# A change to a kernel

A Trainium2 kernel in Tile. Each change is traced through the code before it is run; then its result is given, and at the end why.

## The inputs

From the reference program:

~~~python
kernel_name = 'mk_flamingo_gated_d4_seqx_r4_766c80'
~~~

The reference program's inputs, by name, type and shape:

~~~text
x: float32 [4, 512, 512]
ctx_1024: float32 [4, 512, 256]
fside_BxSx2_0: float32 [4, 512, 2]
g_xattn: float32 [4]
g_ffn: float32 [4]
L0_xattn_Wq: float32 [512, 512]
L0_xattn_bq: float32 [512]
L0_xattn_Wk: float32 [256, 512]
L0_xattn_bk: float32 [512]
L0_xattn_Wv: float32 [256, 512]
L0_xattn_bv: float32 [512]
L0_xattn_Wkv_dca: float32 [256, 1024]
L0_xattn_bkv_dca: float32 [1024]
L0_xattn_qn_w: float32 [32]
L0_xattn_qn_b: float32 [32]
L0_xattn_kn_w: float32 [32]
L0_xattn_kn_b: float32 [32]
L0_xattn_kn_dca_w: float32 [32]
L0_xattn_kn_dca_b: float32 [32]
L0_xattn_Wo: float32 [512, 512]
L0_xattn_bo: float32 [512]
L0_ffn_up_weight: float32 [2048, 512]
L0_ffn_down_weight: float32 [512, 2048]
L0_ffn_up_scale: float32 [2048]
L0_ffn_down_scale: float32 [512]
L0_ffn_output_scale: float32 [1]
L1_xattn_Wq: float32 [128, 256]
L1_xattn_bq: float32 [128]
L1_xattn_Wk: float32 [128, 256]
L1_xattn_bk: float32 [128]
L1_ffn_weight: int8 [512, 512]
L1_ffn_w_scale: float32 [512, 1]
L1_ffn_bias: float32 [512]
L2_xattn_in_proj_w: float32 [512, 256]
L2_xattn_conv_w: float32 [512, 4]
L2_xattn_conv_b: float32 [512]
L2_xattn_x_proj_w: float32 [48, 512]
L2_xattn_dt_proj_w: float32 [512, 16]
L2_xattn_dt_proj_b: float32 [512]
L2_xattn_A_log: float32 [512, 16]
L2_xattn_D: float32 [512]
L2_ffn_gate_w: float32 [8, 512]
L2_ffn_w_gate: float32 [8, 512, 352]
L2_ffn_w_up: float32 [8, 512, 352]
L2_ffn_w_down: float32 [8, 352, 512]
L3_xattn_Wq: float32 [512, 512]
L3_xattn_Wkv: float32 [256, 1024]
L3_xattn_Wout: float32 [512, 512]
L3_xattn_bout: float32 [512]
L3_ffn_Wsh_up: float32 [2, 512, 256]
L3_ffn_Wsh_down: float32 [2, 256, 512]
L3_ffn_Wrt_up: float32 [16, 512, 256]
L3_ffn_Wrt_down: float32 [16, 256, 512]
L3_ffn_W_router: float32 [512, 16]
~~~

## The kernel

This version passes the check below. Parts that the changes do not touch are left out, as marked.

~~~python
import math
from contextlib import ExitStack, contextmanager
import concourse.bass as bass
import concourse.tile as tile
from concourse import mybir
from concourse.masks import make_identity
from concourse._compat import with_exitstack
F32 = mybir.dt.float32
BF16 = mybir.dt.bfloat16
F16 = mybir.dt.float16
I8 = mybir.dt.int8
I32 = mybir.dt.int32
U32 = mybir.dt.uint32
AF = mybir.ActivationFunctionType
ALU = mybir.AluOpType
AX = mybir.AxisListType
P = 128
NB = 4
S = 512
D = 512
DC = D // P
TB = S // P
NT = NB * TB
CTX = 256
CC = CTX // P
class Behind:
    def __init__(self):
        self.waiting = []
    def __call__(self, f, *args, more=False):
        if not more:
            self.end()
        self.waiting.append((f, args))
# ... lines 33 to 36 left out
class Net:
    def __init__(self, ctx, tc, a):
        self.nc, self.tc, self.a = tc.nc, tc, a
        self.last = None
        nc = self.nc
        self.const = ctx.enter_context(tc.tile_pool(name="const", bufs=1))
        self.dp = ctx.enter_context(
            tc.tile_pool(name="rows", bufs=1, space=bass.MemoryType.DRAM)
        )
        self.gx = self.const.tile([P, 4], F32, name="gx")
        self.gf = self.const.tile([P, 4], F32, name="gf")
# ... lines 48 to 50 left out
        for b in range(NB):
            for t in range(b * TB, (b + 1) * TB):
                xt = self.const.tile([P, D], F32, name=f"x_{t}")
                nc.scalar.dma_start(xt, a["x"][t * P : (t + 1) * P, :])
                self.x.append(xt)
        self.ident = self.const.tile([P, P], F32, name="ident")
        make_identity(nc, self.ident)
        self.tri = self.const.tile([P, P], F32, name="tri")
        nc.gpsimd.memset(self.tri, 1.0)
        nc.gpsimd.affine_select(
            out=self.tri, in_=self.tri, pattern=[[1, P]], compare_op=ALU.is_gt, fill=0.0,
            base=0, channel_multiplier=-1,
# ... lines 63 to 72 stand in the diff
        for e in (1e-5, 1e-6):
            t = self.const.tile([P, 1], F32, name=f"eps{len(self.eps)}")
            nc.gpsimd.memset(t, e)
            self.eps[e] = t
        nc.scalar.activation(self.gx, self.gx, AF.Tanh)
        nc.scalar.activation(self.gf, self.gf, AF.Tanh)
    @contextmanager
    def pools(self, **bufs):
        with ExitStack() as stack:
            for name, n in bufs.items():
                space = {"space": bass.MemoryType.PSUM} if name[0:2] == "ps" else {}
# ... lines 84 to 100 stand in the diff
            t, self.a["ctxT"][:, b * S : (b + 1) * S].rearrange("(c p) n -> p c n", p=P)
        )
        return t
    def w(self, name):
        return self.wp.tile([P, 2048], F32, tag="w", name=name)
    def u(self, name):
        return self.up.tile([P, 2048], F32, tag="u", name=name)
    def t(self, name):
        return self.tp.tile([P, 512], F32, tag="t", name=name)
    def s(self, name, n, key=None, dtype=F32):
        return self.sp.tile([P, n], dtype, tag=key or name, name=name)
    def mm(self, name):
        return self.ps1.tile([P, 512], F32, tag="mm", name=name)
    def sc(self, name):
        return self.ps2.tile([P, 2, 512], F32, tag="sc", name=name)
    def bcast(self, name, src):
        t = self.bp.tile([P, 512], F32, tag="bc", name=name)
        self.nc.sync.dma_start(t, src.partition_broadcast(P))
        return t
    def evict(self, i, out, in_):
        if i % 2:
# ... lines 122 to 128 stand in the diff
        mv = mv.rearrange("p (t k) -> p t k", k=2)
        for i, x in enumerate(tiles):
            st = self.s(f"st_{name}_{i}", 6, "st")
# ... lines 132 to 139 stand in the diff
        mv, rs = self.lnstats(name, tiles)
        outs = []
        for i, x in enumerate(tiles):
            xl = out[:, i, :] if out is not None else self.t(f"xl_{name}_{i}")
            nc.vector.tensor_scalar(
                xl, x, mv[:, i, 0:1], rs[:, i : i + 1], op0=ALU.subtract, op1=ALU.mult
# ... lines 146 to 154 stand in the diff
            for i in range(TB):
                nc.tensor.transpose(
                    pt[:, i * P : (i + 1) * P], xl[i][:, c * P : (c + 1) * P], self.ident
                )
            self.evict(c, xT[:, c, :], pt)
        return xT
    def transposed(self, name, src, dst, i=0, tied=False):
        pt = self.mm(f"ptr_{name}")
        for c in range(4):
            ins = self.nc.tensor.transpose(
                pt[:, c * P : (c + 1) * P], src[:, c * P : (c + 1) * P], self.ident
            ).ins
            if tied:
                self.tie(ins)
        self.evict(i, dst, pt.rearrange("p (c n) -> p c n", c=4))
    def chain(self, out, pairs, tied=False):
        for i, (l, r) in enumerate(pairs):
            ins = self.nc.tensor.matmul(
                out, lhsT=l, rhs=r, start=(i == 0), stop=(i == len(pairs) - 1)
            ).ins
            if tied:
                self.tie(ins)
    def tie(self, ins):
        if self.last is not None:
            self.tc.add_manual_dep(
                ins, self.last.name,
                mybir.DependencyInfo(mybir.DependencyClass.NoSync, mybir.DependencyReason.DATA),
                reason="order of products",
            )
        self.last = ins
    def together(self, products, after=()):
        tc = self.tc
        for i, (out, l, r, flags) in enumerate(products):
            with ExitStack() as stack:
                if i:
                    stack.enter_context(tc.high_priority())
                ins = self.nc.tensor.matmul(out, lhsT=l, rhs=r, **flags).ins
            self.tie(ins)
            for other in after if i == 0 else ():
                tc.add_manual_dep(
                    ins, other.name,
                    mybir.DependencyInfo(mybir.DependencyClass.Sync, mybir.DependencyReason.DATA),
                    reason="start together",
                )
    def s0(self):
        nc, a = self.nc, self.a
        H, HD, M, ND = 16, 32, 496, 16
# ... lines 202 to 206 left out
        wo = self.w("s0_wo").rearrange("p (c n) -> p c n", c=DC)
# ... lines 208 to 215 left out
        bo = self.bcast("s0_bo", a["s0_bo"])
# ... lines 217 to 254 left out
        def squares(name, src, va, rows=P):
# ... lines 256 to 258 left out
        def normed(name, v, va, rows=P):
# ... lines 260 to 264 left out
        stats, made = {}, {}
# ... lines 266 to 296 left out
            def turned(k, y, dst, wi):
                pt = self.sc(f"s0_pt{k}_{b}_{y}").rearrange("p i (g n) -> p i g n", g=4)
                for i in range(2):
                    for g in range(4):
                        lo = (2 * y + i) * 512 + g * P
                        nc.tensor.transpose(pt[:, i, g, :], room[k][:, lo : lo + P], self.ident)
                for i in range(2):
                    lo = (2 * y + i) * P
                    nc.scalar.activation(
                        dst[:, :, lo : lo + P], pt[:, i], AF.Identity,
                        scale=nw[:, wi : wi + 1], bias=nw[:, wi + 1 : wi + 2],
                    )
            def xT(y):
                if y == 0:
                    mv, rs = stats[b]
                    room["xl"] = []
                    for i, x in enumerate(xs):
                        xl = self.t(f"s0_xl_{b}_{i}")
                        nc.vector.tensor_scalar(
                            xl, x, mv[:, i, 0:1], rs[:, i : i + 1], op0=ALU.subtract, op1=ALU.mult
                        )
                        room["xl"].append(xl)
                    room["xT"] = self.u(f"s0_xT_{b}").rearrange("p (c n) -> p c n", c=DC)
                pt = self.sc(f"s0_ptx_{b}_{y}")
                for i in range(2):
                    for t in range(TB):
                        nc.tensor.transpose(
                            pt[:, i, t * P : (t + 1) * P],
                            room["xl"][t][:, (2 * y + i) * P : (2 * y + i + 1) * P],
                            self.ident,
                        )
                self.evict(y, room["xT"][:, 2 * y : 2 * y + 2, :], pt)
# ... lines 329 to 462 left out
                pt = self.ps2.tile([P, TB * P], BF16, tag="sc", name=f"s0_ptm_{b}_{g}")
# ... lines 464 to 501 left out
        behind, later = Behind(), Behind()
# ... lines 503 to 553 left out
        def flush(what):
            last, what.waiting = what.waiting, []
# ... lines 556 to 563 left out
        for _ in range(LEAD):
            parts, freed, after = next(beside)
            self.together(parts, freed)
            after()
        for b in range(NB):
# ... lines 569 to 572 left out
            for g in range(4):
                for k in range(TB):
                    n = min(P, M - k * P)
                    prs = [None, None]
                    for i in (1, 0):
                        pl = self.ps4.tile([P, 2, S], F32, tag="pl", name=f"pl_s0_{b}_{g}_{k}_{i}")
                        parts, less = [], []
                        for j in (2 * i, 2 * i + 1):
                            rows = slice(32 * j, 32 * (j + 1))
                            out = pl[0:n, j % 2, :]
                            parts.append((
                                out, kT[rows, g, k * P : k * P + n], qT[rows, g, :],
                                dict(start=True, stop=False),
                            ))
                            less.append((
                                out, ones16[rows, 0:n], maxT[b, g][rows, :],
                                dict(start=False, stop=True),
                            ))
                        more, freed, after = next(beside, None) or ([], [], None)
                        self.together(parts + more, freed)
                        self.together(less)
                        prs[i] = self.up.tile(
                            [P, 2, S], F32, tag="pr", name=f"pr_s0_{b}_{g}_{k}_{i}", bufs=4
                        )
                        nc.scalar.activation(prs[i][0:n], pl[0:n], AF.Exp)
                        if after:
                            after()
                        flush((later, behind)[i])
                        if i == 1:
                            behind(weigh, b, g, k, prs, more=True)
                        slot += 1
# ... lines 604 to 611 stand in the diff
    def residual(self, t, r, gate):
        return self.nc.vector.scalar_tensor_tensor(
            self.x[t], r, gate, self.x[t], op0=ALU.mult, op1=ALU.add
        )
    def s1(self, states, aside):
# ... lines 617 to 619 left out
        for c in range(DC):
# ... lines 621 to 623 left out
            wu.append(t)
        wd = []
        for c in range(4):
# ... lines 627 to 632 left out
            wd.append(v)
# ... lines 634 to 644 left out
        def down(i, f2, hT):
            if f2 == 0:
                accs[i] = [self.mm(f"s1_acc_{i}_{t}") for t in range(HT)]
            for j in range(2):
                f = 2 * f2 + j
                for t in range(HT):
                    ins = nc.tensor.matmul(
                        accs[i][t],
                        lhsT=hT[:, j, t * P : (t + 1) * P],
                        rhs=wd[f // 4][:, f % 4, :],
                        start=(f == 0),
                        stop=(f == FC - 1),
                    ).ins
                    self.tie(ins)
            if f2 == FC // 2 - 1:
                for t in range(HT):
                    r = self.t(f"s1_r_{i}_{t}")
                    nc.vector.tensor_tensor(r, accs[i][t], ds, op=ALU.mult)
                    self.residual(i * HT + t, r, self.gf[:, 0:1])
# ... lines 664 to 731 left out
        MAGIC = 1.5 * 2.0**23
# ... lines 733 to 737 left out
        bias = self.bcast("s3_bias", a["s3_bias"])
# ... lines 739 to 757 left out
                pt = self.ps1.tile([P, 512], BF16, tag="mm", name=f"s3_pt_{b}_{t}")
# ... lines 759 to 772 left out
    def states(self):
# ... lines 774 to 796 left out
        rows = [
            {k: self.dp.tile([n, S], F32, name=f"s4_{k}_{b}") for k, n in names} for b in range(NB)
        ]
# ... lines 800 to 885 left out
        for piece in pieces(0):
# ... lines 887 to 906 left out
        waiting, done, rest = None, None, None
        for b in range(NB):
            todo = pieces(b + 1) if b + 1 < NB else []
            for e in range(EC):
                dl, du = (row(k, b, e) for k in ("dl", "du"))
                y = self.psb.tile([P, 2, S], F32, tag="y", name=f"s4_y_{b}_{e}")
                for n in range(0, N, 2):
# ... lines 914 to 920 left out
                    if done:
                        rest = channels_done(*done)
                        done = None
                    if n == 6:
                        u = row("u", b, e)
                    if n == N - 2:
                        done = b, e, u, y
                    if todo and n % 6 == 2:
                        todo.pop(0)()
                    yield
        summed(*waiting)
        channels_done(*done)()
    def s4(self, aside):
        nc = self.nc
        EC = DC
        for b in range(NB):
# ... lines 937 to 941 left out
            self.ln(f"s4_{b}", self.x[b * TB : (b + 1) * TB], out=g)
            nc.scalar.activation(g4, g4, AF.Silu)
            for e in range(EC):
                nc.vector.tensor_tensor(g[:, e, :], g[:, e, :], y[:, e, :], op=ALU.mult)
            for t in range(TB):
                pt = self.mm(f"s4_pt_{b}_{t}")
                for e in range(EC):
                    nc.tensor.transpose(
# ... lines 950 to 960 stand in the diff
                self.chain(
                    pr[:, t * E : (t + 1) * E],
                    [
                        (xT[:, c, (t % TB) * P : (t % TB + 1) * P], wr[:, c, :])
                        for c in range(DC)
                    ],
                )
        three = lambda v: v.rearrange("p (t e) -> p t e", e=E)
        wide = lambda v: v.unsqueeze(2).to_broadcast([P, NT, E])
        down = self.const.tile([P, E], F32, name=f"{name}_down")
        for e in range(E):
            nc.gpsimd.memset(down[:, e : e + 1], float(E - e))
        down = down.unsqueeze(1).to_broadcast([P, NT, E])
        big = lambda k: self.sp.tile([P, NT * E], F32, tag=f"top_{k}", name=f"{name}_{k}", bufs=1)
        row = lambda k: self.sp.tile([P, NT], F32, tag=f"row_{k}", name=f"{name}_{k}", bufs=1)
        p, q = three(big("p")), three(big("q"))
        m = row("m")
        nc.vector.tensor_reduce(m, three(pr[:, 0 : NT * E]), axis=AX.X, op=ALU.max, negate=True)
        nc.vector.tensor_tensor(p, three(pr[:, 0 : NT * E]), wide(m), op=ALU.add)
        nc.scalar.activation(p, p, AF.Exp)
        nc.vector.tensor_reduce(m, p, axis=AX.X, op=ALU.add)
        nc.vector.reciprocal(m, m)
        nc.vector.tensor_tensor(p, p, wide(m), op=ALU.mult)
        hots, tops = [], []
        for i in range(2):
            top = self.const.tile([P, NT], F32, name=f"{name}_top{i}")
            nc.vector.tensor_reduce(top, p, axis=AX.X, op=ALU.max)
            nc.vector.tensor_tensor(q, p, wide(top), op=ALU.is_equal)
            nc.vector.tensor_tensor(q, q, down, op=ALU.mult)
            nc.vector.tensor_reduce(m, q, axis=AX.X, op=ALU.max)
            hot = three(big(f"hot{i}"))
            nc.vector.tensor_tensor(hot, q, wide(m), op=ALU.is_equal)
            if i == 0:
                nc.vector.scalar_tensor_tensor(p, hot, -2.0, p, op0=ALU.mult, op1=ALU.add)
            hots.append(hot)
            tops.append(top)
        return hots, tops, m, wide
# ... lines 998 to 1002 left out
    def places(self, name, hots, E):
        nc = self.nc
        blocks = self.sorted[name][0]
        MAGIC = 1.5 * 2.0**23
        t3 = lambda v: v.rearrange("p (t e) -> p t e", e=E)
        tmp = lambda k, n: self.sp.tile([P, n], F32, tag=f"pl_{k}", name=f"{name}_{k}", bufs=1)
        room = self.u(f"{name}_room")
        hot, keep, cnt, upto = (room[:, 256 * k : 256 * k + NT * E] for k in range(4))
        nc.vector.tensor_tensor(t3(hot), hots[0], hots[1], op=ALU.add)
        before = self.mm(f"{name}_before")[:, 0 : NT * E]
        inside = self.mm(f"{name}_inside")[:, 0 : NT * E]
        nc.tensor.matmul(before, lhsT=self.tri, rhs=hot, start=True, stop=True)
# ... lines 1015 to 1021 left out
        nc.vector.tensor_tensor_scan(upto, keep, cnt, 0.0, op0=ALU.mult, op1=ALU.add)
# ... lines 1023 to 1026 left out
        nc.vector.tensor_scalar(nb, nb, MAGIC, None, op0=ALU.add)
        nc.vector.tensor_scalar(nb, nb, -MAGIC, None, op0=ALU.add)
        end = tmp("end", E)
        nc.vector.tensor_tensor_scan(
            end, self.ones[:, 0:E], nb, 0.0, op0=ALU.mult, op1=ALU.add
        )
        js = tmp("js", blocks)
        nc.gpsimd.iota(
            js, pattern=[[1, blocks]], base=0, channel_multiplier=0,
            allow_small_or_imprecise_dtypes=True,
        )
        le = room[:, 1024 : 1024 + blocks * E].rearrange("p (j e) -> p j e", e=E)
        nc.vector.tensor_tensor(
            le,
            end.unsqueeze(1).to_broadcast([P, blocks, E]),
            js.unsqueeze(2).to_broadcast([P, blocks, E]),
            op=ALU.is_le,
        )
        of = tmp("of", blocks)
        nc.vector.tensor_reduce(of, le, axis=AX.X, op=ALU.add)
        ofi = self.sp.tile([P, blocks], I32, tag="pl_ofi", name=f"{name}_ofi", bufs=1)
        nc.vector.tensor_scalar(ofi, of, float(E - 1), None, op0=ALU.min)
        nc.vector.tensor_tensor(nb, end, nb, op=ALU.subtract)
        nc.vector.tensor_scalar(nb, nb, float(P), None, op0=ALU.mult)
        nc.vector.tensor_tensor(upto, upto, cnt, op=ALU.subtract)
        nc.vector.tensor_tensor(
            u3, u3, nb.unsqueeze(2).to_broadcast([P, E, NT]), op=ALU.add
        )
# ... lines 1055 to 1147 stand in the diff
            wg, wu = (
                w[:, k * DC * I : (k + 1) * DC * I].rearrange("p (c n) -> p c n", c=DC)
                for k in range(2)
            )
            wd = w[:, 8 * I :].rearrange("p (c n) -> p c n", c=3)
            nc.sync.dma_start(wg, a["s5_wg"][one].rearrange("e (c p) n -> p (e c) n", p=P))
            nc.sync.dma_start(wu, a["s5_wu"][one].rearrange("e (c p) n -> p (e c) n", p=P))
            nc.sync.dma_start(
                wd[:, 0:2, :], a["s5_wd"][one, 0 : 2 * P].rearrange("e (c p) n -> p (e c) n", p=P)
            )
            nc.sync.dma_start(
                wd[0 : I - 2 * P, 2:3, :], a["s5_wd"][one, 2 * P : I].rearrange("e p n -> p e n")
            )
            pg = self.sc(f"pg_s5_{j}")
            for i, ww in enumerate((wg, wu)):
                for k, (lo, n) in enumerate(parts):
                    self.chain(
                        pg[0:n, i, k * P : (k + 1) * P],
                        [(ww[:, c, lo : lo + n], xT[:, c, :]) for c in range(DC)],
                        tied=True,
                    )
            g = self.t(f"g_s5_{j}")
            last = parts[2][1]
            for rows, cols in ((P, slice(0, 2 * P)), (last, slice(2 * P, 3 * P))):
                nc.scalar.activation(g[0:rows, cols], pg[0:rows, 0, cols], AF.Silu)
                nc.vector.tensor_tensor(
                    g[0:rows, cols], g[0:rows, cols], pg[0:rows, 1, cols], op=ALU.mult
                )
            return g, wd
        def down(j, got):
            g, wd = got
            po = self.mm(f"s5_po_{j}")
            self.chain(
                po, [(g[0:n, k * P : (k + 1) * P], wd[0:n, k, :]) for k, (_, n) in enumerate(parts)],
# ... lines 1182 to 1189 stand in the diff
        x = ps.rearrange("p (m h k) -> p m h k", m=2, h=H)
        cos, sin = (v[:, t, :].unsqueeze(1).to_broadcast([P, H, 8]) for v in self.trig)
        for i in range(2):
            tmp = self.t(f"rt_{name}_{i}")[:, 0 : H * 8].rearrange("p (h k) -> p h k", h=H)
            dst = out[:, :, 8 * i : 8 * i + 8]
            nc.vector.tensor_tensor(tmp, x[:, 1, :, :], (sin, cos)[i], op=ALU.mult)
            nc.vector.tensor_tensor(dst, x[:, 0, :, :], (cos, sin)[i], op=ALU.mult)
            nc.vector.tensor_tensor(dst, dst, tmp, op=(ALU.subtract, ALU.add)[i])
    def padded(self, name, n, fill):
        rooms = [
            self.rp.tile([P, 32, 32], F32, tag=f"r{i}", name=f"{name}_r{i}", bufs=1)
            for i in range(n)
        ]
        for r in rooms:
            self.nc.gpsimd.memset(r[:, :, 16:32], 0.0)
            if fill:
                self.nc.gpsimd.memset(r[:, :, 16:17], fill)
        return rooms
    def headsT(self, name, r, put):
        v = r.rearrange("p (g h) k -> p g (h k)", g=8)
        pt = self.sc(f"pt_{name}")
# ... lines 1211 to 1215 left out
        put(pt)
    VW = 32 * 17 + 15
    def keys(self):
        nc, a = self.nc, self.a
        H, HD, VW = 32, 16, self.VW
        pos = self.const.tile([P, NT, 2], F32, name="s6_pos")
        nc.sync.dma_start(pos, a["pos"].rearrange("(t p) k -> p t k", p=P))
        fr = self.const.tile([P, 4], F32, name="s6_fr")
# ... lines 1224 to 1228 left out
        MAGIC = 1.5 * 2.0**23
# ... lines 1230 to 1264 left out
        last = None
# ... lines 1266 to 1294 left out
    def s6(self):
        nc, a = self.nc, self.a
        H, HD, VW = 32, 16, self.VW
        wq = self.w("s6_wq").rearrange("p (c n) -> p c n", c=DC)
        wo = self.w("s6_wo").rearrange("p (c n) -> p c n", c=DC)
        nc.sync.dma_start(wq, a["s6_wq"].rearrange("(c p) n -> p c n", p=P))
        bo = self.bcast("s6_bo", a["s6_bo"])
# ... lines 1302 to 1306 left out
        made, stats = {}, {}
# ... lines 1308 to 1313 left out
        def pieces(b):
            kT, qT = halves("kT", b), halves("qT", b)
            va = self.vp.tile([P, TB, VW], F32, tag="v", name=f"s6_v_{b}")
            made[b] = kT, qT, va
            for y in range(2):
                nc.sync.dma_start(kT[y], self.k6[b][:, 4 * y : 4 * y + 4, :])
            nc.sync.dma_start(va, self.v6[b].rearrange("(k p) n -> p k n", p=P))
            xs = self.x[b * TB : (b + 1) * TB]
            room = {}
            cols = lambda k: slice(k * P, (k + 1) * P)
            def xT(y):
                if y == 0:
                    mv, rs = stats[b]
                    room["xl"] = []
                    for i, x in enumerate(xs):
                        xl = self.t(f"s6_xl_{b}_{i}")
                        nc.vector.tensor_scalar(
                            xl, x, mv[:, i, 0:1], rs[:, i : i + 1], op0=ALU.subtract, op1=ALU.mult
                        )
                        room["xl"].append(xl)
                    room["xT"] = self.up.tile([P, DC, S], F32, tag="xT", name=f"s6_xT_{b}")
                pt = self.sc(f"s6_ptx_{b}_{y}")
                for i in range(2):
                    for t in range(TB):
                        nc.tensor.transpose(
                            pt[:, i, cols(t)], room["xl"][t][:, cols(2 * y + i)], self.ident
# ... lines 1340 to 1348 stand in the diff
                        nc.scalar.copy(
# ... lines 1350 to 1356 stand in the diff
                    out.append(lambda t=t: queryT(t - 1))
            return out + [lambda: None, lambda: queryT(TB - 1)]
        def maxima():
            freed = []
            def turn(b, g):
                qT = made[b][1][g // 4]
                pt = self.mm(f"s6_ptm_{b}_{g}")
# ... lines 1364 to 1371 left out
            for b in range(NB):
                kT, qT = made[b][0:2]
                for g in range(8):
                    for t in range(TB):
                        for y in range(2):
# ... lines 1377 to 1379 left out
                            ps = self.sc(f"ps_s6_{b}_{g}_{t}_{y}")
                            parts = []
                            for i in range(2):
                                rows = slice(32 * (2 * y + i), 32 * (2 * y + i + 1))
# ... lines 1384 to 1389 left out
                            def after(ps=ps, dst=top[g % 2][:, t, 2 * y : 2 * y + 2, 16:17]):
                                with self.tc.high_priority():
                                    i = nc.vector.tensor_reduce(
                                        dst, ps, axis=AX.X, op=ALU.max, negate=True
# ... lines 1394 to 1398 left out
        behind, later = Behind(), Behind()
        avs, o4s = {}, {}
        def flush(what):
            last, what.waiting = what.waiting, []
# ... lines 1403 to 1422 left out
        def norm(b, g, oT):
            if g == 0:
                o4s[b] = self.up.tile([P, TB, D], F32, tag="o", name=f"s6_o_{b}")
            po = self.mm(f"s6_pt_{b}_{g}")
            for t in range(TB):
                ts = slice(t * P, (t + 1) * P)
                nc.tensor.transpose(po[:, ts], oT[:, ts], self.ident)
            v = po.rearrange("p (t h k) -> p t h k", t=TB, h=4)
            ri = self.s(f"s6_ri_{b}_{g}", 16, "s6_ri")
            ri = ri.rearrange("p (t h k) -> p t h k", t=TB, h=4)
            nc.vector.reciprocal(ri, v[:, :, :, 16:17])
            nc.vector.tensor_tensor(
                o4s[b][:, :, 64 * g : 64 * (g + 1)].rearrange("p t (h d) -> p t h d", d=HD),
                v[:, :, :, 0:16],
                ri.to_broadcast([P, TB, 4, HD]),
# ... lines 1438 to 1441 left out
        def project(b, t):
            oT = self.t(f"s6_oTT_{b}_{t}").rearrange("p (c n) -> p c n", c=DC)
            self.transposed(f"s6_o_{b}_{t}", o4s[b][:, t, :], oT, 1)
            behind(projected, b, t, oT, more=True)
            if t < TB - 1:
                behind(project, b, t + 1, more=True)
        def projected(b, t, oT):
            po = self.mm(f"s6_po_{b}_{t}")
            self.chain(po, [(oT[:, c, :], wo[:, c, :]) for c in range(DC)])
# ... lines 1451 to 1463 stand in the diff
            self.together(parts, freed)
            after()
        for b in range(NB):
            kT, qT, _ = made[b]
            todo = pieces(b + 1) if b + 1 < NB else []
            room, count = 64 - LEAD - 2, len(todo)
            slot = 0
            for g in range(8):
                y, gi = g // 4, g % 4
                for k in range(TB):
                    prs = [None, None]
                    for i in (1, 0):
                        pl = self.ps4.tile([P, 2, S], F32, tag="pl", name=f"pl_s6_{b}_{g}_{k}_{i}")
                        parts = []
                        for j in (2 * i, 2 * i + 1):
                            rows = slice(32 * j, 32 * (j + 1))
                            parts.append((
                                pl[:, j % 2, :],
                                kT[y][rows, gi, k * P : (k + 1) * P],
                                qT[y][rows, gi, :],
                                dict(start=True, stop=True),
                            ))
                        more, freed, after = next(beside, None) or ([], [], None)
                        self.together(parts + more, freed)
                        prs[i] = self.up.tile(
                            [P, 2, S], F32, tag="pr", name=f"pr_s6_{b}_{g}_{k}_{i}", bufs=4
                        )
                        nc.scalar.activation(prs[i], pl, AF.Exp)
                        if after:
                            after()
# ... lines 1494 to 1499 left out
                        while i == 0 and todo and (count - len(todo)) * room < slot * count:
                            todo.pop(0)()
            assert not todo
        while behind.waiting or later.waiting:
            flush(later)
            flush(behind)
    def s7(self):
        nc, a = self.nc, self.a
# ... lines 1508 to 1519 stand in the diff
            wd = w[:, 1024:2048].rearrange("p (c n) -> p c n", c=2)
            nc.sync.dma_start(wu, up.rearrange("e (c p) n -> p (e c) n", p=P))
            nc.sync.dma_start(wd, dn.rearrange("e (c p) n -> p (e c) n", p=P))
            return wu, wd
        for e in range(ESH):
            wu, wd = weights(f"sh{e}", a["s7_su"][e : e + 1], a["s7_sd"][e : e + 1])
            for b in range(NB):
                ph = self.sc(f"s7_ph_{e}_{b}")
                for i in range(2):
                    self.chain(
                        ph[:, i, :],
                        [(wu[:, c, i * P : (i + 1) * P], xT[b][:, c, :]) for c in range(DC)],
                    )
                hT = []
                for i in range(2):
                    h = self.t(f"s7_h_{e}_{b}_{i}")
                    nc.scalar.activation(h, ph[:, i, :], AF.Gelu)
                    hT.append(h)
                for t in range(TB):
                    po = self.mm(f"s7_po_{e}_{b}_{t}")
                    self.chain(
                        po, [(hT[i][:, t * P : (t + 1) * P], wd[:, i, :]) for i in range(2)]
                    )
                    self.residual(b * TB + t, po, self.gf[:, 3:4])
        def up(j, xb):
            one = bass.ds(self.expert(ofi, j, ERT), 1)
            wu, wd = weights(f"rt{j}", a["s7_ru"][one], a["s7_rd"][one])
            ph = self.mm(f"s7_ph_{j}")
            for i in range(2):
                self.chain(
                    ph[:, i * P : (i + 1) * P],
                    [(wu[:, c, i * P : (i + 1) * P], xb[:, c, :]) for c in range(DC)],
                    tied=True,
# ... lines 1553 to 1555 left out
            return h, wd
        def down(j, got):
            h, wd = got
            po = self.mm(f"s7_pb_{j}")
            self.chain(
# ... lines 1561 to 1568 stand in the diff
    with net.pools(
        gp=1, cp=1, wp=3, kq=2, vp=2, up=3, bp=3, tp=6, sp=2, ps4=1, ps2=2, ps1=1
    ):
        net.s0()
    with net.pools(cp=2, wp=8, up=2, bp=1, tp=8, sp=2, gp=1, qp=3, ps1=4, psb=1):
        states = net.states()
# ... lines 1575 to 1579 left out
        net.s1(states, aside)
        for _ in states:
            pass
    with net.pools(cp=2, kp=1, rp=1, wp=8, bp=2, tp=10, sp=2, ps2=2, ps1=4):
        keys = net.keys()
        def aside(n):
            with tc.high_priority(offset=-400):
                for _ in range(n):
                    next(keys, None)
        net.s2(aside)
        net.s3(aside)
# ... lines 1591 to 1601 stand in the diff
def lay_out(i):
    import numpy as np
    i = {k: np.asarray(v) for k, v in i.items()}
    flat = lambda k: i[k].reshape(-1, i[k].shape[-1])
    kv = lambda v: np.moveaxis(v.reshape(-1, 16, 2, 32), 2, 1).reshape(-1, 1024)
# ... lines 1607 to 1675 left out
~~~

## The check

Each version is built for the chip and then run in the instruction-level simulator with its race detector on. The run must end, and the outputs must be finite and agree with the reference within bounds. A version can fail by a data race, a semaphore race, a deadlock, NaN or inf, wrong values, a read of memory that it has not written, or a refusal by the build. The simulator fills memory that was never written with NaN and refuses most reads of bytes that still belong to an earlier tile. Tile gives a tile its slot at its first write; tiles of one tag take their slots in the order in which the code first writes them, while other ready work may be reordered; a deadlock over slots is found when the kernel is built.

## Change 1, to the kernel above

~~~diff
--- before.py
+++ after.py
@@ -63,10 +63,27 @@
         )
         self.ones = self.const.tile([P, P], F32, name="ones")
         nc.gpsimd.memset(self.ones, 1.0)
+        self.pcol = self.const.tile([P, 1], F32, name="pcol")
+        nc.gpsimd.iota(
+            self.pcol, pattern=[[0, 1]], base=0, channel_multiplier=1,
+            allow_small_or_imprecise_dtypes=True,
+        )
+        self.fill = self.const.tile([P, 2], F32, name="fill")
+        for i, sign in enumerate((1.0, -1.0)):
+            nc.vector.tensor_scalar(
+                self.fill[:, i : i + 1], self.pcol, sign, sign * 2 * NT * P,
+                op0=ALU.mult, op1=ALU.add,
+            )
+        self.iota = self.const.tile([P, P], F32, name="iota")
+        nc.gpsimd.iota(
+            self.iota, pattern=[[1, P]], base=0, channel_multiplier=0,
+            allow_small_or_imprecise_dtypes=True,
+        )
         self.sorted = {}
         for name, blocks in (("s5", NT * 2 + 7), ("s7", NT * 2 + 15)):
-            rows = [self.dp.tile([blocks * P, D], F32, name=f"{name}_{k}") for k in ("xs", "ys")]
-            self.sorted[name] = (blocks, *rows)
+            xs = self.dp.tile([NT * P, D], F32, name=f"{name}_xs")
+            ys = self.dp.tile([(2 * NT + 1) * P, D], F32, name=f"{name}_ys")
+            self.sorted[name] = (blocks, xs, ys)
         self.ident16 = self.const.tile([P, P], BF16, name="ident16")
         nc.vector.tensor_copy(self.ident16, self.ident)
         self.eps = {}
@@ -84,17 +101,6 @@
                 p = self.tc.tile_pool(name=name, bufs=n, reuse_waits="tile", **space)
                 setattr(self, name, stack.enter_context(p))
             yield
-    def fill(self, row, after):
-        for blocks, xs, _ in self.sorted.values():
-            i = self.nc.gpsimd.dma_start(
-                xs.rearrange("(j p) n -> p j n", p=P),
-                row.unsqueeze(1).to_broadcast([P, blocks, D]),
-            )
-            self.tc.add_manual_dep(
-                i.ins, after.name,
-                mybir.DependencyInfo(mybir.DependencyClass.Sync, mybir.DependencyReason.DATA),
-                reason="after the first loads",
-            )
     def context(self, name, b):
         t = self.cp.tile([P, CC, S], F32, tag="ctx", name=f"ctx_{name}_{b}")
         self.nc.sync.dma_start(
@@ -122,7 +128,7 @@
             self.nc.scalar.copy(out, in_)
         else:
             self.nc.vector.tensor_copy(out, in_)
-    def lnstats(self, name, tiles, key=""):
+    def lnstats(self, name, tiles, key="", root=True):
         nc = self.nc
         n = len(tiles)
         mv = self.s(f"mv_{name}", 2 * n, f"mv{n}{key}")
@@ -132,8 +138,20 @@
             nc.vector.bn_stats(st, x)
             nc.vector.bn_aggr(mv[:, i, :], st)
         rs = self.s(f"rs_{name}", n, f"rs{n}{key}")
-        nc.scalar.activation(rs, mv[:, :, 1], AF.Sqrt, bias=self.eps[1e-5])
-        nc.vector.reciprocal(rs, rs)
+        if root:
+            nc.scalar.activation(rs, mv[:, :, 1], AF.Sqrt, bias=self.eps[1e-5])
+            nc.vector.reciprocal(rs, rs)
+            return mv, rs
+        v, y = self.s(f"nv_{name}", n, "nv"), self.s(f"ny_{name}", n, "ny")
+        nc.vector.tensor_scalar(v, mv[:, :, 1], 1e-5, None, op0=ALU.add)
+        ints = rs.bitcast(I32)
+        nc.vector.tensor_scalar(ints, v.bitcast(I32), 1, None, op0=ALU.logical_shift_right)
+        nc.vector.tensor_scalar(ints, ints, -1, 0x5F3759DF, op0=ALU.mult, op1=ALU.add)
+        for _ in range(4):
+            nc.vector.tensor_tensor(y, rs, rs, op=ALU.mult)
+            nc.vector.tensor_tensor(y, y, v, op=ALU.mult)
+            nc.vector.tensor_scalar(y, y, -0.5, 1.5, op0=ALU.mult, op1=ALU.add)
+            nc.vector.tensor_tensor(rs, rs, y, op=ALU.mult)
         return mv, rs
     def ln(self, name, tiles, out=None):
         nc = self.nc
@@ -146,9 +164,13 @@
             )
             outs.append(xl)
         return outs
-    def lnT(self, name, b, out=None, room=None):
+    def lnT(self, name, b, rows=None, room=None):
         nc = self.nc
-        xl = self.ln(name, self.x[b * TB : (b + 1) * TB], out=out)
+        xl = self.ln(name, self.x[b * TB : (b + 1) * TB])
+        if rows is not None:
+            for i in range(TB):
+                t = b * TB + i
+                nc.sync.dma_start(rows[t * P : (t + 1) * P, :], xl[i])
         xT = (room or self.u)(f"xT_{name}").rearrange("p (c n) -> p c n", c=DC)
         for c in range(DC):
             pt = self.mm(f"pt_{name}_{c}")
@@ -604,8 +626,6 @@
                         while todo and (count - len(todo)) * room < slot * count:
                             todo.pop(0)()
             assert not todo
-            if b == 0:
-                self.fill(bo, self.last)
         while behind.waiting:
             flush(behind)
             flush(later)
@@ -950,11 +970,11 @@
                         pt[:, e * P : (e + 1) * P], g[:, e, t * P : (t + 1) * P], self.ident
                     )
                 self.residual(b * TB + t, pt, self.gx[:, 2:3])
-    def top2(self, name, xl, wr, E, keep=None):
+    def top2(self, name, wr, E, keep=None):
         nc = self.nc
         pr = self.mm(f"{name}_pr")
         for b in range(NB):
-            xT = self.lnT(f"{name}_{b}", b, out=xl[b])
+            xT = self.lnT(f"{name}_{b}", b, rows=self.sorted[name][1])
             if keep is not None:
                 keep.append(xT)
             for t in range(b * TB, (b + 1) * TB):
@@ -1055,93 +1075,133 @@
         nc.vector.tensor_tensor(
             t3(hot), t3(before), upto.rearrange("p (e t) -> p t e", t=NT), op=ALU.add
         )
-        out = []
+        at, blk = tmp("at", 2 * NT), tmp("blk", 2 * NT)
         for i in range(2):
             nc.vector.tensor_tensor(hots[i], hots[i], t3(hot), op=ALU.mult)
-            at = tmp(f"at{i}", NT)
-            nc.vector.tensor_reduce(at, hots[i], axis=AX.X, op=ALU.add)
-            ati = self.const.tile([P, NT], I32, name=f"{name}_ati{i}")
-            nc.vector.tensor_copy(ati, at)
-            out.append(ati)
-        return out, ofi
-    def scatter(self, name, rows, places):
-        nc, tc = self.nc, self.tc
-        xs = self.sorted[name][1]
-        done = []
-        for t in range(NT):
-            for ati in places:
-                i = nc.gpsimd.indirect_dma_start(
-                    out=xs,
-                    out_offset=bass.IndirectOffsetOnAxis(ap=ati[:, t : t + 1].bitcast(U32), axis=0),
-                    in_=rows[t],
-                    in_offset=None,
-                )
-                for other in done:
-                    tc.declare_no_dep(i.ins, other.ins, reason="no two scatters write the same row")
-                done.append(i)
-    def block(self, name, j):
-        if j % 4 == 0:
-            self.rows = self.u(f"{name}_xb_{j}").rearrange("p (k n) -> p k n", k=4)
-            n = min(4, self.sorted[name][0] - j)
-            self.nc.gpsimd.dma_start(
-                self.rows[:, 0:n, :],
-                self.sorted[name][1][j * P : (j + n) * P, :].rearrange("(k p) n -> p k n", p=P),
-            )
-        xT = self.t(f"{name}_xbT_{j}").rearrange("p (c n) -> p c n", c=DC)
-        self.transposed(f"{name}_xb_{j}", self.rows[:, j % 4, :], xT, 1, tied=True)
-        return xT
-    def blocks(self, name, up, down):
+            nc.vector.tensor_reduce(
+                at[:, i * NT : (i + 1) * NT], hots[i], axis=AX.X, op=ALU.add
+            )
+        nc.vector.tensor_scalar(
+            blk, at, 1.0 / P, -0.5 + 0.5 / P, op0=ALU.mult, op1=ALU.add
+        )
+        nc.vector.tensor_scalar(blk, blk, MAGIC, None, op0=ALU.add)
+        nc.vector.tensor_scalar(blk, blk, -MAGIC, None, op0=ALU.add)
+        nc.vector.scalar_tensor_tensor(at, blk, -float(P), at, op0=ALU.mult, op1=ALU.add)
+        inv = self.mm(f"{name}_inv")[:, 0 : 3 * blocks]
+        for i in range(2):
+            ts = slice(i * NT, (i + 1) * NT)
+            one = self.op.tile([P, NT, P], BF16, tag="one", name=f"{name}_one{i}")
+            what = self.op.tile([P, NT, 3, blocks], BF16, tag="what", name=f"{name}_what{i}")
+            nc.vector.tensor_tensor(
+                one,
+                self.iota.unsqueeze(1).to_broadcast([P, NT, P]),
+                at[:, ts].unsqueeze(2).to_broadcast([P, NT, P]),
+                op=ALU.is_equal,
+            )
+            nc.vector.tensor_tensor(
+                what[:, :, 0, :],
+                js.unsqueeze(1).to_broadcast([P, NT, blocks]),
+                blk[:, ts].unsqueeze(2).to_broadcast([P, NT, blocks]),
+                op=ALU.is_equal,
+            )
+            nc.vector.tensor_scalar(
+                what[:, :, 1, :], what[:, :, 0, :], self.pcol, None, op0=ALU.mult
+            )
+            nc.vector.tensor_tensor(
+                what[:, :, 2, :],
+                what[:, :, 0, :],
+                self.iota[:, ts].unsqueeze(2).to_broadcast([P, NT, blocks]),
+                op=ALU.mult,
+            )
+            for t in range(NT):
+                nc.tensor.matmul(
+                    inv,
+                    lhsT=one[:, t, :],
+                    rhs=what[:, t].rearrange("p a j -> p (a j)"),
+                    start=(i == 0 and t == 0),
+                    stop=(i == 1 and t == NT - 1),
+                )
+        inv = inv.rearrange("p (a j) -> p a j", a=3)
+        row, num = tmp("row", blocks), tmp("num", 3 * blocks)
+        num = num.rearrange("p (a j) -> p a j", a=3)
+        nc.vector.tensor_copy(num, inv)
+        nc.vector.tensor_scalar(
+            row, num[:, 0, :], self.fill[:, 1:2], self.fill[:, 0:1], op0=ALU.mult, op1=ALU.add
+        )
+        nc.vector.tensor_tensor(row, row, num[:, 1, :], op=ALU.add)
+        nc.vector.scalar_tensor_tensor(
+            row, num[:, 2, :], float(P), row, op0=ALU.mult, op1=ALU.add
+        )
+        to, fr = (
+            self.sp.tile([P, blocks], I32, tag=f"pl_{k}", name=f"{name}_{k}", bufs=1)
+            for k in ("to", "from")
+        )
+        nc.vector.tensor_copy(to, row)
+        nc.vector.tensor_scalar(fr, to, NT * P - 1, None, op0=ALU.bitwise_and)
+        return (fr, to), ofi
+    def fetch(self, name, j, fr):
+        t = self.bp.tile([P, D], F32, tag="xb", name=f"{name}_xb_{j}", bufs=5)
+        self.nc.gpsimd.indirect_dma_start(
+            out=t,
+            out_offset=None,
+            in_=self.sorted[name][1],
+            in_offset=bass.IndirectOffsetOnAxis(ap=fr[:, j : j + 1].bitcast(U32), axis=0),
+        )
+        return t
+    def blocks(self, name, places, up, down):
         n = self.sorted[name][0]
-        xT, h = self.block(name, 0), None
+        fr, to = places
+        rows, done = {}, []
+        def turned(j):
+            for k in range(j, min(j + 4, n)):
+                if k not in rows:
+                    rows[k] = self.fetch(name, k, fr)
+            xT = self.t(f"{name}_xbT_{j}").rearrange("p (c n) -> p c n", c=DC)
+            self.transposed(f"{name}_xb_{j}", rows.pop(j) if j in rows else None, xT, 1, tied=True)
+            return xT
+        def put(j, po):
+            y = self.bp.tile([P, D], F32, tag="yb", name=f"{name}_yb_{j}", bufs=3)
+            self.evict(j, y, po)
+            i = self.nc.gpsimd.indirect_dma_start(
+                out=self.sorted[name][2],
+                out_offset=bass.IndirectOffsetOnAxis(ap=to[:, j : j + 1].bitcast(U32), axis=0),
+                in_=y,
+                in_offset=None,
+            )
+            for other in done:
+                self.tc.declare_no_dep(i.ins, other.ins, reason="rows of their own")
+            done.append(i)
+        xT, h = turned(0), None
         for j in range(n):
             got = up(j, xT)
             if j + 1 < n:
-                xT = self.block(name, j + 1)
+                xT = turned(j + 1)
             if h is not None:
-                self.put(name, j - 1, down(j - 1, h))
+                put(j - 1, down(j - 1, h))
             h = got
-        self.put(name, n - 1, down(n - 1, h))
+        put(n - 1, down(n - 1, h))
     def expert(self, ofi, j, E):
         return self.nc.sync.value_load(ofi[0:1, j : j + 1], min_val=0, max_val=E - 1)
-    def put(self, name, j, po):
-        if j % 4 == 0:
-            self.results = self.u(f"{name}_y_{j}").rearrange("p (k n) -> p k n", k=4)
-        self.evict(j, self.results[:, j % 4, :], po)
-        k = j % 4
-        if k == 3 or j == self.sorted[name][0] - 1:
-            self.nc.gpsimd.dma_start(
-                self.sorted[name][2][(j - k) * P : (j + 1) * P, :].rearrange(
-                    "(k p) n -> p k n", p=P
-                ),
-                self.results[:, 0 : k + 1, :],
-            )
-    def gather(self, name, places, weights, tiles=range(NT)):
-        nc = self.nc
+    def combine(self, name, weights, tiles):
+        ys = self.sorted[name][2][0 : 2 * NT * P, :].rearrange("(i t p) n -> t p i n", i=2, p=P)
         for t in tiles:
-            for i, (ati, w) in enumerate(zip(places, weights)):
-                y = self.t(f"{name}_g_{t}_{i}")
-                nc.gpsimd.indirect_dma_start(
-                    out=y,
-                    out_offset=None,
-                    in_=self.sorted[name][2],
-                    in_offset=bass.IndirectOffsetOnAxis(ap=ati[:, t : t + 1].bitcast(U32), axis=0),
-                )
-                self.residual(t, y, w[:, t : t + 1])
+            y = self.bp.tile([P, 2, D], F32, tag="y2", name=f"{name}_y2_{t}", bufs=self.y2)
+            self.nc.sync.dma_start(y, ys[t])
+            for i, w in enumerate(weights):
+                self.residual(t, y[:, i, :], w[:, t : t + 1])
     def s5(self):
         nc, a = self.nc, self.a
         E, I = 8, 352
         parts = [(0, P), (P, P), (2 * P, I - 2 * P)]
         wr = self.const.tile([P, DC, E], F32, name="s5_wr")
         nc.sync.dma_start(wr, a["s5_wr"].rearrange("(c p) e -> p c e", p=P))
-        xl = [self.w(f"s5_xl_{b}").rearrange("p (t n) -> p t n", t=TB) for b in range(NB)]
-        hots, tops, m, wide = self.top2("s5", xl, wr, E)
+        hots, tops, m, wide = self.top2("s5", wr, E)
         nc.vector.tensor_tensor(m, tops[0], tops[1], op=ALU.add)
         nc.vector.reciprocal(m, m)
         for top in tops:
             nc.vector.tensor_tensor(top, top, m, op=ALU.mult)
         wt = self.gated("s5", hots, tops, m, self.gf[:, 2:3])
         places, ofi = self.places("s5", hots, E)
-        self.scatter("s5", [xl[t // TB][:, t % TB, :] for t in range(NT)], places)
         def up(j, xT):
             one = bass.ds(self.expert(ofi, j, E), 1)
             w = self.ep.tile([P, 8 * I + 3 * 512], F32, tag="e", name=f"s5_w_{j}")
@@ -1182,8 +1242,8 @@
                 tied=True,
             )
             return po
-        self.blocks("s5", up, down)
-        self.chosen = places, wt
+        self.blocks("s5", places, up, down)
+        self.wt5 = wt
     def rope(self, name, ps, t, out):
         nc = self.nc
         H = 32
@@ -1340,9 +1400,17 @@
                         )
                 nc.scalar.copy(room["xT"][:, 2 * y : 2 * y + 2, :], pt)
             def query(t):
-                pq = self.mm(f"s6_pq_{b}_{t}")
+                if b:
+                    pq = self.mm(f"s6_pq_{b}_{t}")
+                else:
+                    pq = self.sc(f"s6_pq_{b}_{t}")[:, 0, :]
                 self.chain(pq, [(room["xT"][:, c, cols(t)], wq[:, c, :]) for c in range(DC)])
                 self.rope(f"q_{b}_{t}", pq, b * TB + t, ropes[t % 2])
+            def results():
+                self.combine("s5", self.wt5, range(b * TB, (b + 1) * TB))
+                stats[b] = self.lnstats(
+                    f"s6_{b}", self.x[b * TB : (b + 1) * TB], f"s6{b}", root=False
+                )
             def queryT(t):
                 def put(pt):
                     for y in range(2):
@@ -1350,7 +1418,7 @@
                             qT[y][:, :, cols(t)], pt[:, y, :].rearrange("p (g n) -> p g n", g=4)
                         )
                 self.headsT(f"s6q_{b}_{t}", ropes[t % 2], put)
-            out = [lambda: xT(0), lambda: xT(1)]
+            out = [results, lambda: xT(0), lambda: xT(1)]
             for t in range(TB):
                 out.append(lambda t=t: query(t))
                 if t:
@@ -1451,13 +1519,9 @@
             rr = self.t(f"s6_rr_{b}_{t}")
             nc.vector.tensor_tensor(rr, po, bo, op=ALU.add)
             self.residual(b * TB + t, rr, self.gx[:, 3:4])
-        for b in range(NB):
-            self.gather("s5", *self.chosen, range(b * TB, (b + 1) * TB))
-            stats[b] = self.lnstats(f"s6_{b}", self.x[b * TB : (b + 1) * TB], b)
-            if b == 0:
-                for piece in pieces(0):
-                    piece()
-                nc.sync.dma_start(wo, a["s6_wo"].rearrange("(c p) n -> p c n", p=P))
+        for piece in pieces(0):
+            piece()
+        nc.sync.dma_start(wo, a["s6_wo"].rearrange("(c p) n -> p c n", p=P))
         beside = maxima()
         for _ in range(LEAD):
             parts, freed, after = next(beside)
@@ -1508,12 +1572,10 @@
         ESH, ERT, I = 2, 16, 256
         wr = self.const.tile([P, DC, ERT], F32, name="s7_wr")
         nc.sync.dma_start(wr, a["s7_wr"].rearrange("(c p) e -> p c e", p=P))
-        xl = [self.w(f"s7_xl_{b}").rearrange("p (t n) -> p t n", t=TB) for b in range(NB)]
         xT = []
-        hots, tops, m, wide = self.top2("s7", xl, wr, ERT, keep=xT)
+        hots, tops, m, wide = self.top2("s7", wr, ERT, keep=xT)
         wt = self.gated("s7", hots, tops, m, self.gf[:, 3:4])
         places, ofi = self.places("s7", hots, ERT)
-        self.scatter("s7", [xl[t // TB][:, t % TB, :] for t in range(NT)], places)
         def weights(name, up, dn):
             w = self.w(f"s7_w_{name}")
             wu = w[:, 0:1024].rearrange("p (c n) -> p c n", c=DC)
@@ -1561,8 +1623,8 @@
                 po, [(h[:, i * P : (i + 1) * P], wd[:, i, :]) for i in range(2)], tied=True
             )
             return po
-        self.blocks("s7", up, down)
-        self.gather("s7", places, wt)
+        self.blocks("s7", places, up, down)
+        self.combine("s7", wt, range(NT))
 @with_exitstack
 def kernel_body(ctx: ExitStack, tc: tile.TileContext, a: dict, out: bass.AP):
     net = Net(ctx, tc, a)
@@ -1591,11 +1653,13 @@
         net.s4(aside)
         for _ in keys:
             pass
-    with net.pools(wp=4, ep=4, up=6, tp=7, sp=2, ps2=2, ps1=4):
+    net.y2 = 2
+    with net.pools(op=1, ep=4, bp=1, up=3, tp=8, sp=2, ps2=2, ps1=4):
         net.s5()
     with net.pools(wp=2, kq=4, vp=2, up=1, rp=1, tp=8, bp=1, sp=2, ps4=1, ps2=2, ps1=1):
         net.s6()
-    with net.pools(wp=8, up=7, tp=12, sp=2, ps2=2, ps1=4):
+    net.y2 = 4
+    with net.pools(op=1, wp=6, bp=1, up=6, tp=8, sp=2, ps2=2, ps1=4):
         net.s7()
     for t in range(NT):
         tc.nc.sync.dma_start(out[t * P : (t + 1) * P, :], net.x[t])
~~~

### Trace

1. Hunks in order.
- `__init__`: adds `pcol` [P,1], `fill` [P,2], `iota` [P,P]. `xs` becomes 2048 rows and `ys` 33·128 = 4224 rows.
- Method `fill` and its call in s0 are removed.
- `lnstats`: `root=False` adds a Newton rsqrt on VectorE, with tags "nv" and "ny" and I32 bitcasts.
- `lnT`/`top2`: `xl` comes from tag "t" and is stored to `xs` by `nc.sync`.
- `places`: adds `at`, `blk`, PSUM `inv` (tag "mm"), pool `op` (bf16 `one`, `what`), `row`, `num`, `to`, `fr`.
- `fetch`, `blocks`, `combine`: gather from `xs`, scatter to `ys`, plain load of `ys`; tags "xb" (5), "yb" (3), "y2".
- s6: `pq` for b=0 comes from "sc"; `results` heads `pieces`.
- s5/s7: `xl` and `scatter` are dropped; pool sizes change.

2. Constants. `pcol[p] = p`, written by iota before the VectorE reads. `fill[:,0] = p + 4096` and `fill[:,1] = -p - 4096`. `self.fill` no longer names a method, and its only caller is gone. The removed DMA wrote only the old `xs`, which now has another writer.

3. Block and row split. `at` is below 39·128 = 4992 for s5 and 47·128 = 6016 for s7.
- `at=0`: −0.496 rounds to 0.
- `at=127`: 0.992 − 0.496 = 0.496 rounds to 0.
- `at=128`: 0.504 rounds to 1.
The MAGIC pair gives floor(at/128), and `at` becomes at mod 128.

4. The inverse matmul. `inv` is 117 or 141 fp32 columns, within one bank. `start` is set only at i=0, t=0, over 32 matmuls. Does another start clear that bank in between? `before` and `inside` are separate live tiles, so no. The bf16 values are 0/1, p ≤ 127 and `iota[:, ts]` ≤ 31, all exact. `what[:, t]` is contiguous, so `(a j)` merges. With `op=1`, the i=1 `one` waits for the i=0 matmuls, which need nothing from i=1, so no cycle forms.

5. Row numbers. For an occupied slot, `num0=1`, so `row = -r-4096 + r+4096 + p + 128·(16i+t)`, which lies in 0..4095. For an empty slot, `row = 4096 + r`, at most 4223, inside the 4224 rows of `ys`. `fr = to & 2047` gives 128t+p, or r for an empty slot, which lies in `xs`. `lnT` writes all 2048 rows of `xs` over b=0..3. `combine` reads `(i t p)` rows, matching 2048i + 128t + p. Each token has two slots, so rows 0..4095 of `ys` all receive a write, provided the places are distinct. Part of `places` (lines 1015–1026) is left out. The `bitwise_and` has I32 in and out, and the Trainium skill, "DVE: scalar operands, raw-bit mode, write accounting and state across instructions", gives AND as exact on the 32-bit lane.

6. The scatters in `put`. Each is declared independent of every earlier one: `declare_no_dep(i.ins, other.ins, reason="rows of their own")`. Are the rows really their own?
- Within one DMA, block j: occupied rows are distinct tokens and empty rows are 4096+r with distinct r, so indices are unique.
- Across DMAs: the empty-slot row depends on r only, not on j. s5 has 39·128 − 4096 = 896 empty slots for 128 spare rows; s7 has 47·128 − 4096 = 1920. By counting, some spare row is written by at least 7 scatters in s5, whatever the routing.
- The used block count is the sum of ceil(cnt/128) over 8 experts, at most 39. Partly filled blocks end in empty high rows, so row 4223 is written by most experts' last blocks and by every wholly empty trailing block.

7. Does anything else order two such scatters? Tag "yb" has 3 slots, so `evict` into `y_{j+3}` waits for scatter j, and scatter j+3 follows it. Blocks three or more apart are ordered this way. Blocks j, j+1 and j+2 hold different slots and have no such chain. They share the gpsimd queue, but the Trainium skill, "DMA: Bandwidth & Descriptors", states that two DMAs through one engine are not ordered; only the completion semaphore orders them. Do two blocks with a common empty row fall within a distance of 2? Each expert wastes on average about half a block, roughly 512 of the 896 slots in s5, which leaves about three wholly empty blocks at j=36..38. Those write rows 4096..4223 each, one after another. In s7 the waste is about 1024 of 1920, leaving about seven. Even with a single empty block, j=38 shares rows with the last expert's partial block at j=37. These are write-write pairs on DRAM with the dependency removed by hand: a data race. The rows are never read, so values stay right, but the check counts the unordered accesses. In the old code the same declaration was true, since every place was distinct.

8. Slots before that point in s5.
- "xb": `turned(0)` fetches 0..3, and `turned(1)` fetches 4 after popping 0. At most 4 are live after a release, and 5 slots exist.
- "t" with tp=8: `lnT` holds 4 `xl`; `blocks` holds `xT` j and j+1, `g` j−1 and j.
- "u" with up=3: one `xT` per b plus `room`. s7 keeps 4 `xT` plus `room`, which is 5 of 6.
- "mm" with ps1=4: `before`, `inside` and `inv` are 3.
No count exceeds its pool.

9. Space, per partition. s5 old: wp 32 + up 48 + tp 14 = 94 KiB. New: op 4096 + 3744 B, bp 10 + 6 KiB, up 24, tp 16, about 64 KiB. s7 old: 64 + 56 + 24 = 144 KiB. New: 48 + 48 + 16, bp 10 + 6 + 16, op 8.4, about 152 KiB; with `x` at 32 KiB and small constants it stays near 195 of about 208 KiB. s6 gains "y2" at 8 KiB and loses nothing; its total needs tile shapes that are left out.

10. The Newton seed in s6. The shift is on I32 views. `ints·(−1) + 0x5F3759DF` is computed in fp32, which rounds near 2^30 by at most about 128 units of the bit pattern, negligible for a seed. The result is below 2^31. Four iterations reach fp32 precision from a 3.5% start. Whether the builder accepts this integer form, the Trainium skill does not say. `results` runs before `xT(0)` in each list, so `stats[b]` exists at its read. `combine` for b+1 updates `x` tiles before any s6 residual on them. The added piece changes `count`; the `todo` rule ends with `(count − len)·room < slot·count`, and `room` comes from `LEAD`, whose s6 value is left out.

11. Weighing. A build refusal is possible at s6 space or the integer `tensor_scalar` forms, but the printed lines do not show one. The values trace correctly. The fault that the printed lines do show is step 7: neighbouring scatters write the spare rows 4096..4223 of `s5_ys` with their dependency declared away. The forecast is a data race, first met near the end of `blocks("s5")`.

Verdict before the run: it fails with a data race (chance of passing: 36 in 100).

### Result

The version failed with a data race.

~~~text
RaceCondition: Single-core race (core 0)
WRITE(s5_ys_114) without proper synchronization with prior op WRITE(s5_ys_114) that updates DMASW0_49 to 160, but this WRITE only waited on DMASW0_49 >= 144. Both are SDMA packets (numbered per (queue, engine) ring, over the whole run, in the order their producers registered them): prior is packet #72 on SWDGE queue 0 (qPoolDynamic) engine 11; current is packet #74 on SWDGE queue 0 (qPoolDynamic) engine 11: same ring (engine 11), but no packet from #72 up to (not including) #74 carries DMB or WB, and a bit on the later packet itself orders nothing before it. Remedy: DMB or WB on the earlier pa [cut]
Prior Instruction I-13577 :  PL DMACopy wait:S[Activation_49]>=1055 out=[dt.float32@s5_ys_114_set:[[512, 4224], [1, 512]]] in=[dt.float32@s5_yb_33_13573_set:[[512, 128], [1, 512]], dt.uint32@s5_to_11320_set+33:[[39, 128], [1, 1]], R[Pool_last_index_13575]] queue=qPoolDynamic mode=Copy oob_is_err=True cce_op=AluOpType.bypass single_packet=False ant_dge_precooked=False  update:S[DMASW0_49]+=16
Current Instruction I-13697 :  PL DMACopy wait:S[Activation_49]>=1062 out=[dt.float32@s5_ys_114_set:[[512, 4224], [1, 512]]] in=[dt.float32@s5_yb_35_13693_set:[[512, 128], [1, 512]], dt.uint32@s5_to_11320_set+35:[[39, 128], [1, 1]], R[Pool_last_index_13695]] queue=qPoolDynamic mode=Copy oob_is_err=True cce_op=AluOpType.bypass single_packet=False ant_dge_precooked=False  update:S[DMASW2_49]+=16
~~~

## Trying a fix

Steps 6 and 7 found this: I-13577 and I-13697 scatter `s5_yb_33` and `s5_yb_35`, two blocks apart, into `s5_ys_114`, the latter waiting only for DMASW0_49 >= 144, not 160. The repair must make the `declare_no_dep` claim true: separate spare rows per block, s7 included.

~~~diff
--- before.py
+++ after.py
@@ -83,5 +83,5 @@
         for name, blocks in (("s5", NT * 2 + 7), ("s7", NT * 2 + 15)):
             xs = self.dp.tile([NT * P, D], F32, name=f"{name}_xs")
-            ys = self.dp.tile([(2 * NT + 1) * P, D], F32, name=f"{name}_ys")
+            ys = self.dp.tile([(2 * NT + blocks) * P, D], F32, name=f"{name}_ys")
             self.sorted[name] = (blocks, xs, ys)
         self.ident16 = self.const.tile([P, P], BF16, name="ident16")
@@ -1130,4 +1130,10 @@
         )
         nc.vector.tensor_tensor(row, row, num[:, 1, :], op=ALU.add)
+        nc.vector.scalar_tensor_tensor(
+            num[:, 0, :], num[:, 0, :], -1.0, js, op0=ALU.add, op1=ALU.mult
+        )
+        nc.vector.scalar_tensor_tensor(
+            row, num[:, 0, :], -float(P), row, op0=ALU.mult, op1=ALU.add
+        )
         nc.vector.scalar_tensor_tensor(
             row, num[:, 2, :], float(P), row, op0=ALU.mult, op1=ALU.add
~~~

An empty slot r of block j now goes to row 4096 + 128j + r, an occupied one keeps its row, so no two scatters meet. The highest rows, 9087 and 10111, fit the enlarged `ys`; `fr` still masks into written rows of `xs`. No SBUF or PSUM tile is added. The remaining risk is a second fault in s6 or s7 that the early stop hid, such as another race or wrong values from the integer seed. Chance of passing: 80 in 100.

The patched version passed the check.

The pass confirms that with spare rows 4096 + 128j + r no unordered scatter pair is left for the detector, in s5 or s7; the patched version was not run on a chip. The patch cures the fault: the declaration becomes true, no wait is added, and the scatters keep their overlap. It gives up DRAM, 4864 more rows of `ys` in s5 and 5888 in s7. The two hunks were tested only together.

## Why change 1 failed

Two DMA writes on one ring are not ordered against each other; the Trainium skill, "DMA: Bandwidth & Descriptors", leaves that to the completion semaphore. With `declare_no_dep` between scatters, distinct rows must stand in for that wait wherever no slot reuse or semaphore orders the two. The earlier kernel's `scatter` made the same declaration, protected by distinct places. By the code only the checker objects, since `combine` reads `[0 : 2 * NT * P, :]` and never the spare rows (chip: not run).

The trace in hindsight. Steps 6 and 7 decided it, and they hold: the empty-slot row ignores j, and three "yb" slots leave blocks within distance 2 unordered.

Step 7 guessed wholly empty blocks at "j=36..38" from average waste; the message reports a pair at 33 and 35 and does not show which slots were empty. Steps 5, 9 and 10 rested in part on left-out lines: distinct places, the s6 space total and `LEAD`.

The failing version reached the simulator, so the build accepted the s6 space, the I32 `tensor_scalar` forms and `assert not todo`. The patched version passed, so no second fault was hidden behind the race.

To carry over. When indirect scatters are declared independent with `declare_no_dep`, work out the destination index of padding slots as well as real ones, and check that it differs between any two DMAs that no slot reuse or semaphore orders. Rows that nobody reads still count as a write-write race for the detector.
